# A change to a kernel

A Trainium2 kernel in raw Bass. Each change is traced through the code before it is run; then its result is given, and at the end why.

## The reference

~~~python
import numpy as np
import jax
import jax.numpy as jnp
def _softmax(x, axis=-1):
    return jax.nn.softmax(x, axis=axis)
def _gelu(x):
    return jax.nn.gelu(x, approximate=True)
def _silu(x):
    return jax.nn.silu(x)
def _sigmoid(x):
    return jax.nn.sigmoid(x)
def _layernorm(x, axis=-1, eps=1e-05):
    m = jnp.mean(x, axis=axis, keepdims=True)
    v = jnp.var(x, axis=axis, keepdims=True)
    return (x - m) / jnp.sqrt(v + eps)
def _scatter_add(tgt, idx, src, axis=0):
    return tgt.at[idx].add(src)
def _segment_sum(src, seg, n):
    return jax.ops.segment_sum(src, seg, n)
kernel_name = 'mk_adj_resnorm_d1_adj_r2_fc2b85'
def setup_inputs(seed: int=0):
    np.random.seed(seed)
    _w = jnp.asarray
    def _rec_inputs():
        import jax
        import jax.numpy as jnp
        _gk = jax.random.key(seed)
        x = -0.000929 + 1 * jax.random.normal(jax.random.fold_in(_gk, 1), (8192, 128), jnp.float32)
        _a = jax.random.bernoulli(jax.random.fold_in(_gk, 2), 0.000488281, (8192, 8192))
        _a = jnp.logical_or(_a, jnp.eye(8192, dtype=bool))
        _af = _a.astype(jnp.float32)
        _af = _af * jax.random.uniform(jax.random.fold_in(_gk, 3), (8192, 8192), jnp.float32, 0.05, 1)
        adj = _af
        return (x, adj)
    x, adj = _rec_inputs()
    def _L0_gnn_setup():
        import jax, jax.numpy as jnp
        import numpy as np
        N, D = (4096, 128)
        key = jax.random.key(seed)
        k1, k2 = jax.random.split(key)
        h = jax.random.normal(k1, (N, D), dtype=jnp.float32)
        adj = jax.random.uniform(k2, (N, N), dtype=jnp.float32)
        I = jnp.eye(N, dtype=jnp.float32)
        lambda_ = jnp.array(1.0, dtype=jnp.float32)
        return {'h': h, 'adj': adj, 'I': I, 'lambda_': lambda_}
    _L0_gnn_all = _L0_gnn_setup()
    _L0_gnn_in = {k: v for k, v in _L0_gnn_all.items() if k in ('lambda_',)}
    del _L0_gnn_all
    return {'x': x, 'adj': adj, 'L0_gnn_lambda_': _L0_gnn_in['lambda_']}
def reference(x, adj, L0_gnn_lambda_):
    import jax
    import jax.numpy as jnp
    def _L0_gnn_ref(h, adj, I, lambda_):
        import jax, jax.numpy as jnp
        import numpy as np
        N, D = (4096, 128)
        lambda_max = 1.0 + jax.nn.relu(lambda_)
        alpha = (2.0 * lambda_max - 2.0) / lambda_max
        beta = 2.0 / lambda_max
        Ak = alpha * I + beta * adj
        row_sum = Ak.sum(axis=1)
        d_inv_sqrt = jnp.power(row_sum, -0.5)
        d_inv_sqrt = jnp.where(jnp.isinf(d_inv_sqrt), 0.0, d_inv_sqrt)
        A = d_inv_sqrt[:, None] * Ak * d_inv_sqrt[None, :]
        return A @ h
    eye = jnp.eye(8192, dtype=adj.dtype)
    x = _layernorm(x + _L0_gnn_ref(x, adj, eye, L0_gnn_lambda_), axis=-1)
    return x
_drawn_inputs = setup_inputs
def setup_inputs(seed=0):
    import zlib
    import numpy as np
    out = dict(_drawn_inputs(seed))
    spreads = {}
    factors = {}
    for name, (base, spread) in spreads.items():
        noise = np.random.default_rng([zlib.crc32(name.encode()), seed]).standard_normal(out[name].shape)
        drawn = base * np.exp(spread * noise) if base else spread * noise
        out[name] = jnp.asarray(drawn.astype(out[name].dtype))
    for name, factor in factors.items():
        out[name] = (out[name] * factor).astype(out[name].dtype)
    return out
~~~

## The kernel

This version passes the check below. Lines that stand in the diff are not repeated here, as marked.

~~~python
from contextlib import ExitStack
import concourse.bass as bass
from concourse import mybir
ALU = mybir.AluOpType
ACT = mybir.ActivationFunctionType
AXIS = mybir.AxisListType
F32 = mybir.dt.float32
F32R = mybir.dt.float32r
P = 128
K = 4
W = P * K
D = 128
HALF = 2 * W
EPS = 1e-5
SLOTS = 17
BAND = 4
HELD_MAX = 12
LEAD = 4
BANKS = 3
LAG = 2
HI_BUFS = 4
SPLIT_FROM = 3
EPI_SLOTS = 5
Y_BUFS = 4
RESIDENT = 4
TURN_LAG = 2
# ... lines 27 to 32 stand in the diff
    if c == np_ - 4 and r < 4:
        return np_ - 2
    return c if c < np_ - 4 else np_ - 1
class Block:
    def __init__(self, r, c, flat=False):
        self.r, self.c, self.flat = r, c, flat
        self.sum_no = self.flat_no = self.piece = None
        self.opens = False
        self.m = None
        self.halves = []
        self.slot = self.round = None
        self.after_sum = self.after_flat = self.after_product = None
class Item:
    def __init__(self, r, blocks):
        self.r, self.blocks = r, blocks
        self.g = self.bank = self.resident = None
class Step:
    def __init__(self, t, np_, kept, places):
        self.t = t
        row = t + 1
        self.ups = [Block(row, c, (row, c) not in places) for c in range(np_ - 1, t, -1)] if row < np_ else []
        self.flats = [b for b in self.ups if b.flat]
        for j, b in enumerate(self.flats):
            b.piece = j
        self.sums = [b for b in self.ups if not b.flat]
        if self.sums:
            self.sums[0].opens = True
        self.ups = self.flats + self.sums
        held, below, again = [], [], []
        for r in range(row if t >= 0 else 0):
            due = [c for c in range(r, t + 1) if (c if (r, c) in kept else due_step(r, c, np_)) == t]
            if due:
                item = Item(r, [kept.get((r, c)) or Block(r, c) for c in due])
# ... lines 66 to 71 stand in the diff
    def arrange(self):
        ups = [("sum", b) for b in self.ups]
        held = [("mul", x) for x in self.held]
        rest = [("mul", x) for x in self.below + self.again]
        order = []
        if self.below and ups:
            order += [ups.pop(0), rest.pop(0)]
        lead = min(LEAD - 1, len(ups))
        while lead or held:
            if lead:
                order.append(ups.pop(0))
                lead -= 1
            if held:
                order.append(held.pop(0))
        while ups:
            if rest:
                order.append(rest.pop(0))
            order.append(ups.pop(0))
        order += rest
        if not self.ups:
            return order
        row = self.t + 1
        at = max(i for i, e in enumerate(order) if e[0] == "sum") + 1
        if self.below:
            at = max(at, 4)
        out, todo = order[:at] + [("fold", row)], ["rows", "scale", "ready"]
        for e in order[at:]:
            out.append(e)
            if e[0] == "mul" and todo:
                out.append((todo.pop(0), row))
        return out + [(k, row) for k in todo]
class Plan:
    def __init__(self, np_):
        self.np_ = np_
        kept = {}
        places = self.choose(np_)
        self.steps = []
        for t in range(-1, np_):
            st = Step(t, np_, kept, places)
            self.steps.append(st)
            for b in st.sums:
                kept[(b.r, b.c)] = b
        self.number()
        self.place()
    def choose(self, np_):
# ... lines 117 to 123 stand in the diff
                    for s in span:
                        load[s] += 1
        return held
    def split_quota(self, st):
        if st.t < SPLIT_FROM:
            return 0
# ... lines 130 to 151 stand in the diff
                pos += 1
                if kind == "sum":
                    if e.flat:
                        e.flat_no = len(self.flats)
                        self.flats.append(e)
                    else:
                        e.sum_no = len(self.sums)
                        self.sums.append(e)
                    self.loads.append(e)
                    self.at[e] = self.release[e] = pos
                elif kind == "mul":
                    if e.r >= self.np_ - RESIDENT:
                        e.resident = e.r - (self.np_ - RESIDENT)
                    else:
                        e.g = len(self.gathers)
                        self.gathers.append(e)
                        e.bank = e.g % BANKS
# ... lines 169 to 175 stand in the diff
                            split = done * quota // free - (done - 1) * quota // free
# ... lines 177 to 182 stand in the diff
                            self.plain_end[b.c] = 2 * b.m + 2
                        if b not in self.at:
                            self.loads.append(b)
                            self.at[b] = pos
# ... lines 187 to 197 stand in the diff
        return x.g - (BANKS - 1)
    def place(self):
# ... lines 200 to 206 stand in the diff
        for b in self.loads:
            if self.epi is None and b in late and b.sum_no is None:
# ... lines 209 to 214 stand in the diff
                if last[s].m is not None:
                    b.after_product = 2 * last[s].m + 2
                elif last[s].flat:
                    b.after_flat = last[s].flat_no + 1
                else:
                    b.after_sum = last[s].sum_no + 1
            rounds[s] += 1
            b.slot, b.round = s, rounds[s]
            last[s] = b
def flat_parts(j, n):
    run, parts = n * W, []
    lo, end = j * K * W, (j + 1) * K * W
    while lo < end:
        k = lo // run
        hi = min((k + 1) * run, end)
        parts.append((k, lo // (K * W) - k * run // (K * W), lo - j * K * W, hi - j * K * W))
        lo = hi
    return parts
def gnn_resnorm(nc, x, adj, flat, lam, out):
    N = x.shape[0]
    NP = N // W
    LAST = NP - 1
    plan = Plan(NP)
# ... lines 238 to 243 stand in the diff
    final_blocks = [(e, b) for e, x in enumerate(final_items) for b in x.blocks]
    ends = {e: q for q, (e, _) in enumerate(final_blocks)}
    first_resident = NP - RESIDENT
    adj_rows = adj.rearrange("c r p f -> (c r p) f")
    x_rows = x.rearrange("(r p k) d -> (r p) (k d)", p=P, k=K)
    out_rows = out.rearrange("(r p k) d -> (r p) (k d)", p=P, k=K)
    with ExitStack() as ctx:
        def sb(name, shape, dtype=F32):
            return ctx.enter_context(nc.sbuf_tensor(name, shape, dtype))
        def ps(name, shape):
            return ctx.enter_context(nc.psum_tensor(name, shape, F32))
        def sem(name):
            return ctx.enter_context(nc.semaphore(name))
        acc = sb("acc", [P, first_resident * W])
        part = sb("part", [P, HALF])
        xin = sb("xin", [P, W])
        y = sb("y", [P, 2, W])
# ... lines 261 to 267 stand in the diff
        ident = sb("ident", [P, P])
        lam_sb = sb("lam_sb", [P, 1])
        coef = sb("coef", [P, 8])
        alpha, beta = coef[:, 4:5], coef[:, 3:4]
# ... lines 272 to 277 stand in the diff
        own = sb("own", [P, NP * K])
        nbr = sb("nbr", [P, NP * K])
        stats = sb("stats", [P, 2, K, 6])
        mv = sb("mv", [P, NP, K, 2])
        rstd = sb("rstd", [P, NP, K])
        shift = sb("shift", [P, NP, K])
        var_eps = sb("var_eps", [P, K])
        nmean = sb("nmean", [P, K])
        with ExitStack() as early:
            slots = [early.enter_context(nc.sbuf_tensor(f"slot{s}", [P, K * W], F32)) for s in range(SLOTS)]
        slots_r = [sb(f"slot_r{s}", [P, K * W], F32R) for s in range(SLOTS)]
        prod = ps("prod", [P, BANKS * 512])
        row_ps = ps("row_ps", [P, 512])
        resident = ps("resident", [P, RESIDENT * 512])
        slot_loaded = [sem(f"slot_loaded{s}") for s in range(SLOTS)]
        x_loaded = sem("x_loaded")
        xe_loaded = [sem(f"xe_loaded{e}") for e in range(NP)]
        lam_loaded = sem("lam_loaded")
        pool_set = sem("pool_set")
        ident_set = sem("ident_set")
        dve_chain = sem("dve_chain")
        pool_chain = sem("pool_chain")
        summed = sem("summed")
        flat_summed = sem("flat_summed")
        folded = sem("folded")
        row_summed = sem("row_summed")
        pow_asked = sem("pow_asked")
# ... lines 305 to 310 stand in the diff
        gathered = sem("gathered")
        scales_ready = sem("scales_ready")
        staged = sem("staged")
        own_scaled = sem("own_scaled")
        transposed = sem("transposed")
        mixed = sem("mixed")
        stats_done = sem("stats_done")
        norm_ready = sem("norm_ready")
        normed = sem("normed")
        stored = sem("stored")
        def adj_block(b):
            if b.flat:
                return flat[flat_from[b.r] + b.piece]
            return adj_rows[(b.c * NP + b.r) * P:(b.c * NP + b.r + 1) * P, :]
        def bank(x):
# ... lines 326 to 331 stand in the diff
            j = r - first_resident
            return slots[plan.epi[K]][:, j * W:(j + 1) * W]
        def turned(e):
# ... lines 335 to 340 stand in the diff
            return ap.rearrange("p (k d) -> p k d", k=K)
        block = ctx.enter_context(nc.Block())
        @block.sync
        def _(sp):
            def load_x(r):
                if r >= 1:
                    sp.wait_ge(y_ready, r)
                sp.dma_start(xin[:, :], x_rows[r * P:(r + 1) * P, :]).then_inc(x_loaded, 16)
            def load(b):
                if b.after_sum is not None:
                    sp.wait_ge(summed, b.after_sum)
                if b.after_flat is not None:
                    sp.wait_ge(flat_summed, b.after_flat)
                if b.after_product is not None:
# ... lines 355 to 365 stand in the diff
            for st in plan.steps:
                for n, (kind, e) in enumerate(st.order):
                    if kind == "sum":
                        load(e)
                    elif kind == "mul":
                        for b in e.blocks:
                            if b.sum_no is None:
                                load(b)
                    if n == 8 and 0 <= st.t < LAST:
                        load_x(st.t + 1)
                if st.t == LAST - 1:
                    for e, x in enumerate(final_items):
                        load_own(e, x)
            for e, x in enumerate(final_items):
                sp.wait_ge(normed, e + 1)
                sp.dma_start(out_rows[x.r * P:(x.r + 1) * P, :], own_x(e)).then_inc(stored, 16)
            sp.wait_ge(stored, NP * 16)
        @block.tensor
        def _(pe):
            def product(x, b):
# ... lines 386 to 392 stand in the diff
                split = [h for h, _ in b.halves]
                plain = [k for k in range(K) if k // 2 not in split]
                done = 0
                for k in plain:
                    done += 1
                    mm = pe.matmul(bank(x), y[:, p, k * D:(k + 1) * D], slots[b.slot][:, k * W:(k + 1) * W],
                                   start=(begins and done == 1), stop=(last and done == K),
                                   skip_group_check=x.resident is not None)
# ... lines 401 to 412 stand in the diff
                                  start=False, stop=False, skip_group_check=x.resident is not None)
                        mm = pe.matmul(bank(x), y_lo[:, q, cols], hi_k, start=False, stop=(last and done == K),
                                       skip_group_check=x.resident is not None)
# ... lines 416 to 423 stand in the diff
                if x.resident is None:
                    pe.wait_ge(gathered, x.g + 1)
# ... lines 426 to 432 stand in the diff
                for k in range(K):
                    mm = pe.transpose(turned(e)[:, k * P:(k + 1) * P], panel(x.r)[:, k::K], ident[:, :])
                mm.then_inc(transposed, 1)
            for st in plan.steps[:-1]:
                for kind, e in st.order:
                    if kind == "mul":
                        for b in e.blocks:
                            product(e, b)
                    elif kind == "rows":
                        row_sums(e)
            for q, (e, b) in enumerate(final_blocks):
                product(final_items[e], b)
                for f, end in ends.items():
                    if end + TURN_LAG == q:
                        turn(f)
            for f, end in ends.items():
                if end + TURN_LAG >= len(final_blocks):
                    turn(f)
        @block.vector
        def _(dve):
            link_count = [0]
            gather_count = [0]
            def link(ins):
# ... lines 456 to 462 stand in the diff
            link(nc.vector.tensor_scalar(coef[:, 2:3], coef[:, 0:1], 2.0, -2.0, ALU.mult, ALU.add))
            link(nc.vector.tensor_scalar(beta, coef[:, 1:2], 2.0, None, ALU.mult))
            link(nc.vector.tensor_tensor(alpha, coef[:, 2:3], coef[:, 1:2], ALU.mult))
            def block_sum(b):
                src = slots[b.slot][:, :]
                wait_load(dve, b)
                if b.opens:
                    if b.r >= 1:
                        dve.wait_ge(row_summed, b.r)
                    nc.vector.tensor_tensor(part[:, :], src[:, :HALF], src[:, HALF:], ALU.add).then_inc(summed, 1)
                else:
                    dve.wait_ge(summed, b.sum_no)
                    link(nc.vector.tensor_tensor(part[:, :], part[:, :], src[:, :HALF], ALU.add))
                    nc.vector.tensor_tensor(part[:, :], part[:, :], src[:, HALF:], ALU.add).then_inc(summed, 1)
            def split_lo(b):
                for h, n in b.halves:
# ... lines 479 to 485 stand in the diff
                    nc.vector.tensor_tensor(panel(x.r), panel(x.r), bank(x), ALU.add).then_inc(gathered, 1)
            def gather_to(count):
# ... lines 488 to 519 stand in the diff
            def ready(r):
                dve.wait_ge(pow_done, r + 1)
                d = d_all[:, r * K:(r + 1) * K]
                link(nc.vector.tensor_tensor(d, rs[:, 4, :], rs[:, 3, :], ALU.mult))
# ... lines 524 to 537 stand in the diff
                dve.wait_ge(transposed, e + 1)
                dve.wait_ge(own_scaled, e + 1)
                for k in range(K):
                    cols = slice(k * D + 1, (k + 1) * D)
                    ins = nc.vector.scalar_tensor_tensor(z[:, cols], turned(e)[:, cols],
                                                         nbr[:, r * K + k:r * K + k + 1], z[:, cols],
                                                         ALU.mult, ALU.add)
                ins.then_inc(mixed, 1)
                dve.wait_ge(mixed, e + 1)
                for k in range(K):
                    ins = nc.vector.bn_stats(stats[:, b, k, :], z[:, k * D:(k + 1) * D])
                link(ins)
                for k in range(K):
                    ins = nc.vector.bn_aggr(mv[:, e, k, :], stats[:, b, k, :])
                ins.then_inc(stats_done, 1)
            dve.wait_ge(pool_set, 1)
            for st in plan.steps[:-1]:
                for kind, e in st.order:
                    if kind == "sum":
                        if not e.flat:
                            block_sum(e)
                    elif kind == "mul":
                        for b in e.blocks:
                            split_lo(b)
                        if e.g is not None:
                            gather_to(e.g - LAG + 1)
                    elif kind == "fold":
                        fold(e)
                    elif kind == "scale":
                        scale(e)
                    elif kind == "ready":
                        ready(e)
            dve.wait_ge(y_ready, NP)
            nc.vector.tensor_scalar(nbr[:, :], d_all[:, :], beta, None, ALU.mult)
            link(nc.vector.tensor_tensor(d_sq[:, :], d_all[:, :], d_all[:, :], ALU.mult))
            link(nc.vector.tensor_scalar(own[:, :], d_sq[:, :], alpha, 1.0, ALU.mult, ALU.add))
            nc.vector.sem_inc(scales_ready, 1)
            gather_to(plan.first_final)
            for q, (e, b) in enumerate(final_blocks):
                split_lo(b)
                for f, end in ends.items():
                    if end + LAG == q and final_items[f].g is not None:
                        gather_to(final_items[f].g + 1)
                    if end + STATS_LAG == q:
                        panel_stats(f)
            for f, end in ends.items():
                if end + LAG >= len(final_blocks) and final_items[f].g is not None:
                    gather_to(final_items[f].g + 1)
                if end + STATS_LAG >= len(final_blocks):
                    panel_stats(f)
        @block.gpsimd
        def _(pool):
            link_count = [0]
            def link(ins):
                link_count[0] += 1
                ins.then_inc(pool_chain, 1)
                pool.wait_ge(pool_chain, link_count[0])
            nc.gpsimd.memset(neg_half[:, :], -0.5)
            nc.gpsimd.memset(neg_one[:, :], -1.0)
            nc.gpsimd.memset(eps[:, :], EPS)
            nc.gpsimd.memset(y[:, :, :], 1.0)
            nc.gpsimd.memset(flat_sum[:, :, :, :], 0.0)
            link(nc.gpsimd.memset(ident[:, :], 0.0))
            nc.gpsimd.affine_select(out=ident[:, :], in_=ident[:, :], compare_op=ALU.not_equal, fill=1.0,
                                    base=0, pattern=[[-1, P]], channel_multiplier=1).then_inc(ident_set, 1)
            nc.gpsimd.memset(acc[:, :], 0.0).then_inc(pool_set, 1)
            pool.wait_ge(pool_set, 1)
            def centre(r):
                pool.wait_ge(x_loaded, 16 * (r + 1))
                v = by_k(xin[:, :])
                nc.gpsimd.tensor_tensor(v[:, :, 1:], v[:, :, 1:], v[:, :, 0:1].to_broadcast([P, K, D - 1]),
                                        ALU.subtract).then_inc(x_centred, 1)
            def power(r):
                pool.wait_ge(pow_asked, r + 1)
                nc.gpsimd.tensor_tensor(rs[:, 4, :], rs[:, 2, :], neg_half[:, :], ALU.pow).then_inc(pow_done, 1)
            def scale_own(e):
                r = final_items[e].r
                pool.wait_ge(xe_loaded[e], 16)
                z = by_k(own_x(e))
                nc.gpsimd.tensor_tensor(z, z, own[:, r * K:(r + 1) * K].unsqueeze(2).to_broadcast([P, K, D]),
                                        ALU.mult).then_inc(own_scaled, 1)
            def norm_scales(e):
                pool.wait_ge(stats_done, e + 1)
                link(nc.gpsimd.tensor_tensor(var_eps[:, :], mv[:, e, :, 1], eps[:, :], ALU.add))
                nc.gpsimd.tensor_tensor(nmean[:, :], mv[:, e, :, 0], neg_one[:, :], ALU.mult)
                link(nc.gpsimd.tensor_tensor(rstd[:, e, :], var_eps[:, :], neg_half[:, :], ALU.pow))
                nc.gpsimd.tensor_tensor(shift[:, e, :], nmean[:, :], rstd[:, e, :],
                                        ALU.mult).then_inc(norm_ready, 1)
            centre(0)
            for r in range(NP):
                power(r)
                if r + 1 < NP:
                    centre(r + 1)
            pool.wait_ge(scales_ready, 1)
            for e in range(NP):
                scale_own(e)
            for e in range(NP):
                norm_scales(e)
        @block.scalar
        def _(act):
# ... lines 638 to 646 stand in the diff
                for k, j, lo, hi_ in flat_parts(b.piece, flat_of[b.r]):
                    part_of = slots[b.slot][:, lo:hi_]
                    ins = nc.scalar.activation(part_of, part_of, ACT.Copy, accum_out=flat_sum[:, b.r, k, j:j + 1])
# ... lines 650 to 660 stand in the diff
                z = own_x(e)
                act.wait_ge(norm_ready, e + 1)
                for k in range(K):
                    ins = nc.scalar.activation(z[:, k * D:(k + 1) * D], z[:, k * D:(k + 1) * D], ACT.Identity,
                                               bias=shift[:, e, k:k + 1], scale=rstd[:, e, k:k + 1])
                ins.then_inc(normed, 1)
            act.wait_ge(pool_set, 1)
            for st in plan.steps[:-1]:
                for kind, e in st.order:
                    if kind == "sum":
                        if e.flat:
                            flat_sums(e)
                    elif kind == "mul":
                        for b in e.blocks:
                            split_hi(b)
            for q, (e, b) in enumerate(final_blocks):
                split_hi(b)
                for f, end in ends.items():
                    if end + 1 == q and final_items[f].resident is not None:
                        stage(final_items[f])
# ... lines 681 to 686 stand in the diff
    import numpy as np
    import concourse.bacc as bacc
    from concourse.bass_utils import run_bass_kernel_spmd
    x, adj, lam = np.asarray(x), np.asarray(adj), np.asarray(L0_gnn_lambda_)
    NP = x.shape[0] // W
    blocks = adj.reshape(NP, W, NP, P, K).transpose(2, 0, 3, 4, 1).reshape(NP, NP, P, K * W)
    flats = []
    for st in Plan(NP).steps:
        if st.flats:
            rows = adj[(st.t + 1) * W:(st.t + 2) * W].reshape(P, K, NP, W)[:, :, [b.c for b in st.flats], :]
            flats.append(rows.reshape(P, len(st.flats), K * W).transpose(1, 0, 2))
    arrays = {"x_dram": np.ascontiguousarray(x), "adj_dram": np.ascontiguousarray(blocks),
              "flat_dram": np.ascontiguousarray(np.concatenate(flats)),
              "lam_dram": np.ascontiguousarray(lam.reshape(1, 1))}
    nc = bacc.Bacc("TRN2", target_bir_lowering=False, num_devices=1)
    args = [nc.dram_tensor(n, a.shape, mybir.dt.from_np(a.dtype), kind="ExternalInput").ap()
            for n, a in arrays.items()]
    out = nc.dram_tensor("out_dram", x.shape, F32, kind="ExternalOutput").ap()
    gnn_resnorm(nc, *args, out)
    r = run_bass_kernel_spmd(nc, [arrays], core_ids=[0])
    return r.results[0]["out_dram"]
~~~

## The check

Each version is built for the chip and then run in the instruction-level simulator with its race detector on. The run must end, and the outputs must be finite and agree with the reference within bounds. A version can fail by a data race, a semaphore race, a deadlock, NaN or inf, wrong values, a read of memory that it has not written, or a refusal by the build. The simulator fills memory that was never written with NaN and refuses most reads of bytes that still belong to an earlier tile. The race detector takes semaphore waits and drains, with what follows from them, as order. Queue order serves between TensorE's matmuls and transposes, except in the row-tile case below; on another engine it does not order a compute instruction's write after an earlier compute instruction's read, whatever the distance. It also counts as data races, when nothing orders them, two engines on one PSUM bank and 32-partition quadrant, reads included; two matmuls from different row tiles of one tiling mode into one bank and quadrant; and two Pool instructions in which different Q7 cores both read or both write the same 16 partitions, the cores being counted from each operand's start partition. A wait on an engine's compute instruction covers its earlier compute instructions. Most reads of SBUF or PSUM bytes last written under another tensor's name are refused, padding included.

## Change 1, to the kernel above

~~~diff
--- before.py
+++ after.py
@@ -27,6 +27,9 @@
 STATS_LAG = 4
 NORM_LAG = 9
 LOAD_US = 2.49
+FLAT_FROM = 11
+WIDE_FROM = 11
+WIDE_SLOTS = 2
 def due_step(r, c, np_):
     if c == np_ - 5:
         return np_ - 4 + r % 2
@@ -66,6 +69,8 @@
                 (held if due == [t] and (r, t) in kept else again).append(item)
         if t >= 0:
             below = [Item(r, [Block(r, t)]) for r in range(row, np_)]
+        if row == np_:
+            again.sort(key=lambda x: (x.r < np_ - RESIDENT - 2, x.r))
         self.held, self.below, self.again = held, below, again
         self.items = held + below + again
         self.order = self.arrange()
@@ -117,7 +122,7 @@
         held = set()
         load = [0] * (np_ + 1)
         for d in range(np_):
-            for r in range(np_ - d):
+            for r in range(min(np_ - d, FLAT_FROM)):
                 span = range(r, r + d + 1)
                 if d < BAND or all(load[s] < HELD_MAX for s in span):
                     held.add((r, r + d))
@@ -130,22 +135,23 @@
         gathers = sum(x.r < self.np_ - RESIDENT for x in st.items)
         products = sum(len(x.blocks) for x in st.items)
         loads = len(st.ups) + sum(b.sum_no is None for x in st.items for b in x.blocks)
-        vector = 0.6 * gathers + 2.4 * len(st.sums) + (6.0 if st.ups else 2.7 * self.np_)
-        tensor = 3.41 * products + (2 if st.ups else 0.64 * self.np_)
-        even = int((tensor - vector) / 1.557)
+        vector = 0.6 * gathers + 2.44 * len(st.sums) + (6.2 if st.ups else 2.4 * self.np_)
+        tensor = 3.41 * products + (1 if st.ups else 0.64 * self.np_)
+        even = int((0.97 * tensor - vector) / 1.43)
         if st.t < self.np_ // 2:
-            even = min(even, int((tensor - LOAD_US * loads + 6) / 0.427))
+            even = min(even, int((tensor - LOAD_US * loads + 4) / 0.31))
         return max(0, min(2 * products, even))
     def number(self):
         self.products, self.sums, self.flats, self.halves, self.loads = [], [], [], [], []
         self.split_end, self.plain_end = {}, {}
         self.at, self.release = {}, {}
         self.last_lower = {}
-        self.gathers = []
+        self.gathers, self.half_step = [], []
         pos = 0
         for st in self.steps:
             quota = self.split_quota(st)
-            forced = [b for x in st.items for b in x.blocks if b.c < st.t]
+            oldest = st.t if st.ups else st.t - 1
+            forced = [b for x in st.items for b in x.blocks if b.c < oldest]
             free = sum(len(x.blocks) for x in st.items) - len(forced)
             quota, done = max(0, min(quota - 2 * len(forced), 2 * free)), 0
             for kind, e in st.order:
@@ -169,7 +175,7 @@
                     for b in e.blocks:
                         b.m = len(self.products)
                         self.products.append(b)
-                        if b.c < st.t:
+                        if b.c < oldest:
                             split = 2
                         else:
                             done += 1
@@ -177,6 +183,7 @@
                         for h in range(2 - split, 2):
                             b.halves.append((h, len(self.halves)))
                             self.halves.append(2 * b.m + h + 1)
+                            self.half_step.append(st.t)
                         if split:
                             self.split_end[b.c] = 2 * b.m + 2
                         if split < 2:
@@ -187,11 +194,19 @@
                         self.release[b] = pos
                         if b.c == b.r - 1:
                             self.last_lower[b.r] = e
+        self.wide_half = next(n for n, v in enumerate(self.half_step) if v >= WIDE_FROM)
+        last = {}
+        self.hi_user = []
+        for n in range(len(self.halves)):
+            self.hi_user.append(last.get(self.hi_buf(n)))
+            last[self.hi_buf(n)] = n
         final = self.steps[-1]
         rotating = [x for x in final.items if x.g is not None]
         self.first_final = rotating[0].g
         for i, x in enumerate(rotating):
             x.bank = i % 2
+    def hi_buf(self, n):
+        return n % HI_BUFS if n < self.wide_half else (n - self.wide_half) % (HI_BUFS + 2 * WIDE_SLOTS)
     def bank_free(self, x):
         if x.g >= self.first_final:
             return max(self.first_final, x.g - 1)
@@ -200,7 +215,8 @@
         last = [None] * SLOTS
         rounds = [0] * SLOTS
         free = set(range(SLOTS))
-        self.epi = None
+        self.epi = self.wide = None
+        wide = {b for st in self.steps if st.t >= WIDE_FROM for x in st.items for b in x.blocks}
         late = {b for st in self.steps[-2:] for x in st.items for b in x.blocks}
         def freed(s):
             return self.release[last[s]] if last[s] else 0
@@ -209,6 +225,10 @@
                 self.epi = sorted(free, key=freed)[:EPI_SLOTS]
                 self.epi_before = [last[s] for s in self.epi]
                 free -= set(self.epi)
+            if self.wide is None and b in wide:
+                self.wide = sorted(free, key=freed)[:WIDE_SLOTS]
+                self.wide_before = [last[s] for s in self.wide]
+                free -= set(self.wide)
             s = min(free, key=freed)
             assert freed(s) < self.at[b]
             if last[s]:
@@ -238,6 +258,7 @@
     flat_of = {st.t + 1: len(st.flats) for st in plan.steps}
     flat_from = {r: sum(flat_of[q] for q in range(r)) for r in flat_of}
     PARTS = max((p[1] + 1 for r, n in flat_of.items() for j in range(n) for p in flat_parts(j, n)), default=1)
+    held_sums = {st.t + 1: len(st.sums) for st in plan.steps}
     sums_to = {st.t + 1: sum(len(v.sums) for v in plan.steps if v.t <= st.t) for st in plan.steps}
     final = plan.steps[-1]
     final_items = [e for _, e in final.order]
@@ -261,7 +282,6 @@
         y_hi = sb("y_hi", [P, Y_BUFS, W], F32R)
         y_lo = sb("y_lo", [P, Y_BUFS, W], F32R)
         hi = sb("hi", [P, HI_BUFS, HALF], F32R)
-        ones = sb("ones", [P, 1])
         neg_half = sb("neg_half", [P, K])
         neg_one = sb("neg_one", [P, K])
         eps = sb("eps", [P, K])
@@ -272,6 +292,7 @@
         rs = sb("rs", [P, 5, K])
         flat_sum = sb("flat_sum", [P, NP, K, PARTS])
         flat_all = sb("flat_all", [P, K])
+        row_all = sb("row_all", [P, K])
         base = sb("base", [P, K])
         d_all = sb("d_all", [P, NP * K])
         d_sq = sb("d_sq", [P, NP * K])
@@ -305,6 +326,7 @@
         pow_done = sem("pow_done")
         x_centred = sem("x_centred")
         y_ready = sem("y_ready")
+        y_parts = sem("y_parts")
         hi_ready = sem("hi_ready")
         lo_ready = sem("lo_ready")
         multiplied = sem("multiplied")
@@ -326,6 +348,12 @@
             if x.resident is not None:
                 return resident[:, x.resident * 512:(x.resident + 1) * 512]
             return prod[:, x.bank * 512:(x.bank + 1) * 512]
+        def hi_part(n, dtype=F32R):
+            j = plan.hi_buf(n)
+            if j < HI_BUFS:
+                return hi[:, j, :] if dtype == F32R else hi[:, j, :].bitcast(F32)
+            s, cols = plan.wide[(j - HI_BUFS) // 2], slice(j % 2 * HALF, (j % 2 + 1) * HALF)
+            return slots_r[s][:, cols] if dtype == F32R else slots_r[s][:, cols].bitcast(F32)
         def panel(r):
             if r < first_resident:
                 return acc[:, r * W:(r + 1) * W]
@@ -335,6 +363,13 @@
             return row_ps[:, :] if e % 2 else prod[:, 2 * 512:3 * 512]
         def wait_load(eng, b):
             eng.wait_ge(slot_loaded[b.slot], 16 * b.round)
+        def slot_free(eng, b):
+            if b.m is not None:
+                eng.wait_ge(multiplied, 2 * b.m + 2)
+            elif b.flat:
+                eng.wait_ge(flat_summed, b.flat_no + 1)
+            else:
+                eng.wait_ge(summed, b.sum_no + 1)
         def own_x(e):
             return slots[plan.epi[e // K]][:, e % K * W:(e % K + 1) * W]
         def by_k(ap):
@@ -355,11 +390,7 @@
                     sp.wait_ge(multiplied, b.after_product)
                 sp.dma_start(slots[b.slot][:, :], adj_block(b)).then_inc(slot_loaded[b.slot], 16)
             def load_own(e, x):
-                before = plan.epi_before[e // K]
-                if before.m is not None:
-                    sp.wait_ge(multiplied, 2 * before.m + 2)
-                else:
-                    sp.wait_ge(summed, before.sum_no + 1)
+                slot_free(sp, plan.epi_before[e // K])
                 sp.dma_start(own_x(e), x_rows[x.r * P:(x.r + 1) * P, :]).then_inc(xe_loaded[e], 16)
             sp.dma_start(lam_sb[:, :], lam[0:1, 0:1].to_broadcast([P, 1])).then_inc(lam_loaded, 16)
             load_x(0)
@@ -386,7 +417,8 @@
                 p, q = b.c % 2, b.c % Y_BUFS
                 first, last = b is x.blocks[0], b is x.blocks[-1]
                 begins = first and (x.resident is None or b.c == 0)
-                pe.wait_ge(y_ready, b.c + 1)
+                if len(b.halves) < 2:
+                    pe.wait_ge(y_ready, b.c + 1)
                 if first and x.resident is None and plan.bank_free(x) > 0:
                     pe.wait_ge(gathered, plan.bank_free(x))
                 wait_load(pe, b)
@@ -401,12 +433,13 @@
                     if k % 2:
                         mm.then_inc(multiplied, 1)
                 for h, n in b.halves:
+                    pe.wait_ge(y_parts, b.c - SPLIT_FROM + 1)
                     pe.wait_ge(lo_ready, n + 1)
                     for j in range(2):
                         done += 1
                         k = 2 * h + j
                         cols = slice(k * D, (k + 1) * D)
-                        hi_k = hi[:, n % HI_BUFS, j * W:(j + 1) * W]
+                        hi_k = hi_part(n)[:, j * W:(j + 1) * W]
                         pe.matmul(bank(x), y_hi[:, q, cols], hi_k, start=(begins and done == 1), stop=False,
                                   skip_group_check=x.resident is not None)
                         pe.matmul(bank(x), y_hi[:, q, cols], slots_r[b.slot][:, k * W:(k + 1) * W],
@@ -416,8 +449,11 @@
                     mm.then_inc(multiplied, 1)
             def row_sums(r):
                 pe.wait_ge(folded, r + 1)
+                if r == 0:
+                    pe.wait_ge(ident_set, 1)
+                n = P if held_sums[r] else 1
                 for k in range(K):
-                    mm = pe.matmul(row_ps[:, k:k + 1], part[:, k:W:K], ones[:, :], start=True, stop=True)
+                    mm = pe.transpose(row_ps[:, k * P:k * P + n], part[:n, k:W:K], ident[:n, :n])
                 mm.then_inc(row_summed, 1)
             def turn(e):
                 x = final_items[e]
@@ -426,7 +462,6 @@
                 else:
                     pe.wait_ge(staged, sum(v.resident is not None for v in final_items[:e + 1]))
                 if e == 0:
-                    pe.wait_ge(ident_set, 1)
                     pe.wait_ge(gathered, plan.first_final)
                 if e >= 2:
                     pe.wait_ge(mixed, e - 1)
@@ -456,7 +491,6 @@
                 link_count[0] += 1
                 ins.then_inc(dve_chain, 1)
                 dve.wait_ge(dve_chain, link_count[0])
-            link(nc.vector.memset(ones[:, :], 1.0))
             dve.wait_ge(lam_loaded, 16)
             link(nc.vector.tensor_scalar(coef[:, 0:1], lam_sb[:, :], 0.0, 1.0, ALU.max, ALU.add))
             link(nc.vector.reciprocal(coef[:, 1:2], coef[:, 0:1]))
@@ -479,7 +513,7 @@
                     cols = slice(h * HALF, (h + 1) * HALF)
                     dve.wait_ge(hi_ready, n + 1)
                     nc.vector.tensor_tensor(slots_r[b.slot][:, cols], slots[b.slot][:, cols],
-                                            hi[:, n % HI_BUFS, :].bitcast(F32), ALU.subtract).then_inc(lo_ready, 1)
+                                            hi_part(n, F32), ALU.subtract).then_inc(lo_ready, 1)
             def gather(x):
                 if x.resident is None:
                     dve.wait_ge(multiplied, 2 * x.blocks[-1].m + 2)
@@ -488,32 +522,45 @@
                 while gather_count[0] < count:
                     gather(plan.gathers[gather_count[0]])
                     gather_count[0] += 1
+            def low_row(r):
+                x = plan.last_lower[r]
+                if x.resident is None:
+                    gather_to(x.g + 1)
+                    dve.wait_ge(gathered, x.g + 1)
+                    lower = panel(r)
+                else:
+                    dve.wait_ge(multiplied, 2 * x.blocks[-1].m + 2)
+                    lower = bank(x)
+                if held_sums[r]:
+                    dve.wait_ge(summed, sums_to[r])
+                    return nc.vector.tensor_tensor(part[0:1, :W], part[0:1, :W], lower[0:1, :], ALU.add)
+                dve.wait_ge(row_summed, r)
+                return nc.vector.tensor_copy(part[0:1, :W], lower[0:1, :])
             def fold(r):
                 if flat_of[r]:
                     dve.wait_ge(flat_summed, flat_from[r] + flat_of[r])
                     link(nc.vector.tensor_reduce(flat_all[:, :], flat_sum[:, r, :, :], AXIS.X, ALU.add))
                     nc.vector.tensor_scalar(base[:, :], flat_all[:, :], beta, alpha, ALU.mult, ALU.add)
-                dve.wait_ge(summed, sums_to[r])
-                ins = nc.vector.tensor_tensor(part[:, :W], part[:, :W], part[:, W:], ALU.add)
-                if r >= 1:
-                    link(ins)
-                    x = plan.last_lower[r]
-                    if x.resident is None:
-                        gather_to(x.g + 1)
-                        dve.wait_ge(gathered, x.g + 1)
-                        lower = panel(r)
-                    else:
-                        dve.wait_ge(multiplied, 2 * x.blocks[-1].m + 2)
-                        lower = bank(x)
-                    ins = nc.vector.tensor_tensor(part[0:1, :W], part[0:1, :W], lower[0:1, :], ALU.add)
+                if held_sums[r]:
+                    dve.wait_ge(summed, sums_to[r])
+                    ins = nc.vector.tensor_tensor(part[:, :W], part[:, :W], part[:, W:], ALU.add)
+                    if r >= 1:
+                        link(ins)
+                        ins = low_row(r)
+                else:
+                    ins = low_row(r)
                 ins.then_inc(folded, 1)
             def scale(r):
                 dve.wait_ge(row_summed, r + 1)
+                if held_sums[r]:
+                    link(nc.vector.tensor_reduce(row_all[:, :], by_k(row_ps[:, :]), AXIS.X, ALU.add))
+                    row = row_all[:, :]
+                else:
+                    row = row_ps[:, 0:W:P]
                 if flat_of[r]:
-                    link(nc.vector.scalar_tensor_tensor(rs[:, 0, :], row_ps[:, 0:K], beta, base[:, :],
-                                                        ALU.mult, ALU.add))
+                    link(nc.vector.scalar_tensor_tensor(rs[:, 0, :], row, beta, base[:, :], ALU.mult, ALU.add))
                 else:
-                    link(nc.vector.tensor_scalar(rs[:, 0, :], row_ps[:, 0:K], beta, alpha, ALU.mult, ALU.add))
+                    link(nc.vector.tensor_scalar(rs[:, 0, :], row, beta, alpha, ALU.mult, ALU.add))
                 link(nc.vector.tensor_scalar(rs[:, 1, :], rs[:, 0, :], 0.0, None, ALU.is_equal))
                 nc.vector.tensor_tensor(rs[:, 2, :], rs[:, 0, :], rs[:, 1, :], ALU.add).then_inc(pow_asked, 1)
                 link(nc.vector.tensor_scalar(rs[:, 3, :], rs[:, 1, :], -1.0, 1.0, ALU.mult, ALU.add))
@@ -524,14 +571,13 @@
                 dve.wait_ge(x_centred, r + 1)
                 if r >= 2:
                     dve.wait_ge(multiplied, max(plan.plain_end.get(r - 2, 0), plan.split_end.get(r - Y_BUFS, 0)))
-                ins = nc.vector.tensor_tensor(by_k(y[:, r % 2, :])[:, :, 1:], by_k(xin[:, :])[:, :, 1:],
-                                              d.unsqueeze(2).to_broadcast([P, K, D - 1]), ALU.mult)
+                nc.vector.tensor_tensor(by_k(y[:, r % 2, :])[:, :, 1:], by_k(xin[:, :])[:, :, 1:],
+                                        d.unsqueeze(2).to_broadcast([P, K, D - 1]), ALU.mult).then_inc(y_ready, 1)
                 if r >= SPLIT_FROM:
-                    link(ins)
+                    dve.wait_ge(y_ready, r + 1)
                     link(nc.vector.tensor_copy(y_hi[:, r % Y_BUFS, :], y[:, r % 2, :]))
-                    ins = nc.vector.tensor_tensor(y_lo[:, r % Y_BUFS, :], y[:, r % 2, :],
-                                                  y_hi[:, r % Y_BUFS, :].bitcast(F32), ALU.subtract)
-                ins.then_inc(y_ready, 1)
+                    nc.vector.tensor_tensor(y_lo[:, r % Y_BUFS, :], y[:, r % 2, :],
+                                            y_hi[:, r % Y_BUFS, :].bitcast(F32), ALU.subtract).then_inc(y_parts, 1)
             def panel_stats(e):
                 b, r = e % 2, final_items[e].r
                 z = own_x(e)
@@ -638,9 +684,11 @@
             def split_hi(b):
                 for h, n in b.halves:
                     wait_load(act, b)
-                    if n >= HI_BUFS:
-                        act.wait_ge(multiplied, plan.halves[n - HI_BUFS])
-                    nc.scalar.activation(hi[:, n % HI_BUFS, :], slots[b.slot][:, h * HALF:(h + 1) * HALF],
+                    if plan.hi_user[n] is not None:
+                        act.wait_ge(multiplied, plan.halves[plan.hi_user[n]])
+                    elif plan.hi_buf(n) >= HI_BUFS:
+                        slot_free(act, plan.wide_before[(plan.hi_buf(n) - HI_BUFS) // 2])
+                    nc.scalar.activation(hi_part(n), slots[b.slot][:, h * HALF:(h + 1) * HALF],
                                          ACT.Copy).then_inc(hi_ready, 1)
             def flat_sums(b):
                 wait_load(act, b)
@@ -650,11 +698,7 @@
                 ins.then_inc(flat_summed, 1)
             def stage(x):
                 if x.resident == 0:
-                    before = plan.epi_before[K]
-                    if before.m is not None:
-                        act.wait_ge(multiplied, 2 * before.m + 2)
-                    else:
-                        act.wait_ge(summed, before.sum_no + 1)
+                    slot_free(act, plan.epi_before[K])
                 act.wait_ge(multiplied, 2 * x.blocks[-1].m + 2)
                 nc.scalar.activation(panel(x.r), bank(x), ACT.Copy).then_inc(staged, 1)
             def normalise(e):
@@ -681,6 +725,8 @@
                     if end + NORM_LAG == q:
                         normalise(f)
             for f, end in ends.items():
+                if end + 1 >= len(final_blocks) and final_items[f].resident is not None:
+                    stage(final_items[f])
                 if end + NORM_LAG >= len(final_blocks):
                     normalise(f)
 def kernel(x, adj, L0_gnn_lambda_):
~~~

### Trace

1. Hunks in order:
 - Constants FLAT_FROM, WIDE_FROM, WIDE_SLOTS.
 - `again.sort` for the last step.
 - `choose` holds only r < 11.
 - New quota numbers; `oldest` replaces `st.t` in the split choice.
 - `half_step`, `wide_half`, `hi_user`, `hi_buf`: 8 hi buffers from step 11.
 - `place` reserves two wide slots.
 - `held_sums`; `ones` removed; `row_all` added; semaphore `y_parts` added.
 - `hi_part`, `slot_free`; `load_own` and `stage` use the latter.
 - PE: `y_ready` wait only with a plain half, `y_parts` wait per split half; row sums become transposes; `ident_set` wait moved.
 - DVE: `low_row`, `fold`, `scale`, `ready` rewritten.
 - ACT: `split_hi` waits by `hi_user`; tail `stage` added.

2. Which blocks are held (NP = 16)? Bands d = 0..3 with r <= 10 give load 10 mid-range. For d = 4 the `HELD_MAX` test admits r = 0, 1, 5, 6, 10; afterwards every d = 5 span meets a load of 12. So rows 11..15 are flat only. `flat_of` is 5, 4, 3, 2, 1 there, and `held_sums` is 0.

3. Is `flat_parts` right for small n? n = 1: run = W, j = 0 yields k = 0..3, each with j' = 0. n = 3: k = 1 gets pieces [3W,4W) with j' = 0 and [4W,6W) with j' = 1; k = 3 at 9W gets 2 - 36W//(4W*4) style arithmetic, that is 2 - 9//4 = 0. Indices stay distinct. PARTS stays 4, from n = 11. Unwritten parts are zero by the Pool memset.

4. Do slots run out once two are reserved? `b in wide` has no `sum_no` test, so kept block (8,11), loaded at step 7, already triggers it. From there 15 slots rotate. Tightest is t = 9: 12 held at the start, column 9 releases five, row 10 loads five sums. The order is flat, (10,9), sum, held, sum, held, sum, and so on. Held count peaks at 13, with the flat and (10,9) slots released at earlier positions, so `assert freed(s) < self.at[b]` holds. At t = 10 there are no sums. At epilogue choice 15 - 5 = 10 remain, with few held. The early reservation costs only room.

5. Wide slots: ACT writes `slots_r[s]`, PE reads `slots_r[s]`, DVE reads `slots_r[s]...bitcast(F32)`: one name throughout. They leave `free`, so no later DMA writes them. The first user of each of buffers 4..7 has `hi_user` None and takes `slot_free(act, plan.wide_before[...])`. A kept predecessor has m set before `place`; its product waited on DVE work later than its sum. A flat predecessor is from about step 7, already past on ACT. Closed.

6. Hi reuse at the switch: n = `wide_half` takes buffer 0, whose last user may be n - 1. The wait is `plan.halves[hi_user]`, 2m+h+1, reached when PE completes that half. That PE half needs `lo_ready` of its own n, which precedes. No cycle. PE passed `lo_ready`, so DVE's read of hi is covered too.

7. `y_parts`: PE waits b.c - 3 + 1. For c = 11, 9 increments come from r = 3..11. No halves exist for c < 3, since the quota is 0 for t < 3 and forced blocks have c >= 11. Does the early `y_ready` release xin too soon? The incrementing instruction is xin's last reader. y[:, r%2] is read by the y_hi and y_lo instructions and rewritten at r+2; many `link` waits lie between, and a wait covers the engine's earlier instructions. `link` after the y_hi copy orders the y_lo read.

8. `oldest` is 14 in the last step, so c = 14 may go plain and read y buffer 0. ready(15) writes buffer 1 and there is no ready(16), so y14 survives. c = 12 and 13 stay forced, in y_hi buffers 0 and 1, kept to the end. c = 11 runs at 11, 12 or 13, and ready(15) waits `split_end` of 11.

9. Row sums. The transpose puts part[:n, k::4] into row_ps columns k*128..k*128+n. With n = 128 the reduce over d gives the old ones-product. With n = 1, `row_ps[:, 0:W:P]` picks columns 0, 128, 256, 384, all written. Partition 0 of the lower sum carries it because y column 0 is 1. ident is [1,1] and the output [128,1], one PSUM bank. All four transposes start at partition 0, so one row tile. `ident_set` is waited at r == 0, before every later transpose.

10. `low_row` without held sums: `row_summed >= r` precedes the overwrite of part[0:1]. For r = 12..15 it reads a resident bank after `multiplied` of (r, r-1). PE's next write to that bank is column r, after `y_ready` or `y_parts` of r, both from later DVE instructions. As the Trainium skill's PSUM page has it, engines must be kept apart per bank and quadrant; these waits do so. Only one PSUM tensor input occurs in each DVE instruction.

11. Is `base` read stale in the flat-only `scale`? Its write is not linked, and the Trainium skill's VectorE page says program order does not make such a read safe. But `folded` is raised by a later DVE instruction, PE waits on it, and DVE waits `row_summed, r + 1`. That covers the write. `row_all` is linked.

12. Last step order: rows 10, 11, 12..15, 0..9. Block counts are 1, 4, 4, 3, 2, 1, 3, 3, 3, 3, 4, 4, 4, 4, 4, 3; ends are 0, 4, 8, 11, 13, 14, 17, 20 and so on. turn(e) waits for panel_stats(e-2): e = 4 turns at 15 with stats(2) at 12; e = 5 turns at 16 with stats(3) at 15; e = 6 turns at 19 with stats(4) at 17. In each case DVE is not required to pass PE. stage runs at end+1 and turn at end+2; normalise at end+9 follows stats at end+4. Rotating banks alternate: row 0 (bank 0) waits for row 10's gather, row 2 starts at 21 and row 0 is gathered at 19. `resident == 0` is still staged first. Bank 2 and row_ps serve the turns only after `gathered >= first_final` and the earlier scale reads.

13. Step 14: the order has 7 entries, fold at position 4, three products follow and carry rows, scale and ready. (15,14) is at position 2, before the fold. Step 3's k = 3 figure is simply 9//4 = 2, giving 0.

14. Space, bytes per partition: acc 24576, part 4096, xin 2048, y 4096, y_hi and y_lo 16384, hi 16384, slots 139264: 206848. ident 512, flat_sum 1024, four NP*K arrays 1024, mv 512, rstd and shift 512, stats 192: 210624. Small ones are about 300. The limit is about 208 KiB. `ones` leaves and `row_all` adds 16 bytes, so it fits with about 2 KiB. With one new semaphore the count stays below the 256 on the core, of which some are reserved.

15. Weighing: no fault was found. The riskiest new access is ACT's first write to the wide slots, closed by `slot_free(act, plan.wide_before[...])`; next is the relaxed `y_ready`, closed by `pe.wait_ge(y_parts, ...)`. Remaining doubt lies in the one-row transposes and the reordered last step. The forecast is that it passes.

Verdict before the run: it passes the check (chance of passing: 82 in 100).

### Result

The version passed the check.

## Why change 1 passed

A near version read memory that it had not written, or went out of bounds:

~~~text
RuntimeError: Attempt to read data for sbuf tensor slot10 (id: 44) accessed memory that's potentially conflicting with
  - slot_r10 (line 270, 
~~~

From that version to this one:

~~~diff
--- before.py
+++ after.py
@@ -70,4 +70,6 @@
         if t >= 0:
             below = [Item(r, [Block(r, t)]) for r in range(row, np_)]
+        if row == np_:
+            again.sort(key=lambda x: (x.r < np_ - RESIDENT - 2, x.r))
         self.held, self.below, self.again = held, below, again
         self.items = held + below + again
@@ -149,5 +151,6 @@
         for st in self.steps:
             quota = self.split_quota(st)
-            forced = [b for x in st.items for b in x.blocks if b.c < st.t]
+            oldest = st.t if st.ups else st.t - 1
+            forced = [b for x in st.items for b in x.blocks if b.c < oldest]
             free = sum(len(x.blocks) for x in st.items) - len(forced)
             quota, done = max(0, min(quota - 2 * len(forced), 2 * free)), 0
@@ -173,5 +176,5 @@
                         b.m = len(self.products)
                         self.products.append(b)
-                        if b.c < st.t:
+                        if b.c < oldest:
                             split = 2
                         else:
@@ -351,5 +354,5 @@
                 return hi[:, j, :] if dtype == F32R else hi[:, j, :].bitcast(F32)
             s, cols = plan.wide[(j - HI_BUFS) // 2], slice(j % 2 * HALF, (j % 2 + 1) * HALF)
-            return slots_r[s][:, cols] if dtype == F32R else slots[s][:, cols]
+            return slots_r[s][:, cols] if dtype == F32R else slots_r[s][:, cols].bitcast(F32)
         def panel(r):
             if r < first_resident:
@@ -723,4 +726,6 @@
                         normalise(f)
             for f, end in ends.items():
+                if end + 1 >= len(final_blocks) and final_items[f].resident is not None:
+                    stage(final_items[f])
                 if end + NORM_LAG >= len(final_blocks):
                     normalise(f)
~~~

From step 11 on, `hi_buf` yields buffers 0 to 7, of which 4 to 7 live in two reserved slots. ACT writes them through `hi_part(n)`, under the name `slots_r[s]`. PE reads the same name. DVE needs a float32 view for the subtraction, and `slots_r[s][:, cols].bitcast(F32)` supplies it without changing the name.

The near version returned `slots[s][:, cols]` there. Those are the same bytes under another tensor's name, and its run was refused: a read of `slot10` in potential conflict with `slot_r10`. The message is cut off. That the reader is the DVE subtraction is likely, from the one differing line that changes a name. The deciding rule is the checker's: most reads of bytes last written under another tensor's name are refused.

The bytes are safe as well. `place` takes the wide slots out of `free`, so no later load lands there. The first write waits through `slot_free(act, plan.wide_before[...])`, and each reuse waits on `plan.halves[plan.hi_user[n]]`.

The earlier `y_ready` increment is closed by `pe.wait_ge(y_parts, b.c - SPLIT_FROM + 1)` before split operands are read. A row without held sums reads only columns 0, 128, 256 and 384 of `row_ps`, all written by the transposes.

The trace in hindsight. The forecast was right. Step 5 decided it: one name for ACT, PE and DVE, slots out of `free`, first use behind `slot_free`. Recounted and correct: d = 4 admits rows 0, 1, 5, 6 and 10; the final ends 0, 4, 8, 11, 13, 14, 17, 20; 210624 bytes before the small buffers.

Step 3 miswrites the term in "2 - 36W//(4W*4)", though its value is the same: the code's term is `k * run // (K * W)`, which is 9W//4W = 2. The index 0 stands, and step 13 restates it.

The pass settles, for build and simulator, the doubts left in step 15: the one-row transposes and the reordered last step. It also settles the slot assertion of step 4 and the fit of step 14. A chip run is not run.

To carry over. When scratch buffers are moved into slots that exist under two tensor names, check that every reader, dtype views included, uses the name last written, and that the first write waits for the slot's previous user.
